# A change to a kernel

A Trainium2 kernel in raw Bass. Each change is traced through the code before it is run; then its result is given, and at the end why.

## The inputs

From the reference program:

~~~python
kernel_name = 'mk_flamingo_gated_d1_seqx_r4_4e5f4d'
~~~

The reference program's inputs, by name, type and shape:

~~~text
x: float32 [8, 256, 512]
ctx_2048: float32 [8, 256, 512]
mask_BxS2_bk0: bool [8, 256]
g_xattn: float32 [1]
g_ffn: float32 [1]
L0_ffn_w_router: float32 [8, 512]
L0_ffn_w_gate: float32 [8, 192, 512]
L0_ffn_w_up: float32 [8, 192, 512]
L0_ffn_w_down: float32 [8, 512, 192]
~~~

## The kernel

This version passes the check below. Parts that the changes do not touch are left out, as marked.

~~~python
import concourse.bass as bass
from concourse import mybir
from concourse.alu_op_type import AluOpType as ALU
from contextlib import ExitStack
B, S, D = 8, 256, 512
T = B * S
E, I = 8, 192
NTK = 16
EARLY = [(0, 0), (0, 1), (1, 0), (1, 1), (2, 0)]
NE = len(EARLY)
NR = 40
NT = NE + 39
NTP = NE + NR
NF = 2 * T // 128
KC = 4
DW = 520
NB = 5
NPAD = 2
OFF = 128 * NPAD
ROWS = OFF + T
NU = 5 * E
NST = 8
PRE = 15
WHEN = [3, 4, 5, 6, 6, 7, 8, 9, 10, 10, 11, 12, 13, 14, 15]
MORE = 6
SHIFT = 3
FIRST = [sum(e == f for f, _ in EARLY) for e in range(E)]
NXT = 7
EPS = 1e-5
SCALE = float(D) ** -0.5
RB = 5
AHEAD = 12
def flamingo(nc, x, ctxn, ctxt, mask, gates, wr, wgu, wd1, wd2, cst, cstb, out):
    fp32 = mybir.dt.float32
    f32r = mybir.dt.float32r
# ... lines 36 to 39 left out
    ACT = mybir.ActivationFunctionType
    AX = mybir.AxisListType
    x2s = nc.dram_tensor("x2s", [ROWS, DW], fp32, kind="Internal").ap()
    ctx = ExitStack()
    with ctx:
        def sb(name, shape, dt=fp32, where=None):
            return (where or ctx).enter_context(nc.sbuf_tensor(name, shape, dt))
        def pb(name):
            return ctx.enter_context(nc.psum_tensor(name, [128, 512], fp32))
        def sem(name):
            return ctx.enter_context(nc.semaphore(name))
# ... lines 51 to 57 left out
        CS = sb("CS", [128, 546 + NTP])
# ... lines 59 to 76 left out
        CB = sb("CB", [128, 272], bf16)
# ... lines 78 to 81 left out
        WR = sb("WR", [128, KC, E])
        WS = sb("WS", [128, 2, 512])
# ... lines 84 to 94 left out
        GB = sb("GB", [128, 10])
# ... lines 96 to 98 left out
        MS = sb("MS", [128, NTK, E], bf16)
        IXI = sb("IXI", [128, NTP], i32)
        ER = sb("ER", [1, NR], i32)
        EE = sb("EE", [1, E], i32)
        TF = sb("TF", [1, 39])
        TW = sb("TW", [1, 39])
        TN = sb("TN", [1, 3], i32)
        LN = sb("LN", [1, 2], i32)
# ... lines 107 to 112 left out
        X = sb("X", [128, NXT, DW], where=a)
        CX = sb("CX", [128, 2, 2, DW], where=a)
        P = sb("P", [128, 2, S], where=a)
        PT = sb("PT", [128, 2, 2, 128], where=a)
        Y2 = sb("Y2", [128, 2, D], where=a)
        CT = sb("CT", [128, 2, KC, S + E], where=a)
        XL = sb("XL", [128, D], where=a)
        XLT = sb("XLT", [128, 2, KC, 128], where=a)
        TA = sb("TA", [128, 2, 4, 128], f16, where=a)
        TB = sb("TB", [128, 2, 4, 128], f16, where=a)
        ioh = sb("ioh", [128, 128], f16, where=a)
        Z = sb("Z", [128, DW], where=a)
# ... lines 125 to 136 left out
        OH = sb("OH", [128, 2, 2, E], where=a)
# ... lines 138 to 151 left out
        Tsb = sb("Tsb", [128, 128], where=a)
# ... lines 153 to 155 left out
        NX = 6
        EJ = sb("EJ", [128, NR, E], where=b_)
        sb("gap0", [128, 2 * DW - NR * E], where=b_)
        SG = sb("SG", [128, 2, I], where=b_)
        H = sb("H", [128, 2, 256], where=b_)
# ... lines 161 to 166 left out
        YT = sb("YT", [128, NB, D], where=b_)
        XG = sb("XG", [128, NX, DW], where=b_)
        b_.close()
        A0, A1, S0, S1 = [pb(n) for n in ("A0", "A1", "S0", "S1")]
        PV = ctx.enter_context(nc.psum_tensor("PV", [128, 1024], fp32))
        PO, PL = PV[:, 0:512], PV[:, 512:1024]
        PC, PTB = pb("PC"), pb("PTB")
        SC = [S0, S1]
        HV = DW // 2
        V0 = 512 - HV
        CW = PC[:, 16:32]
        WM = PTB[:, 144:152]
        CN = PL[:, 0:8]
        CNE = PC[:, 48:56]
        IXE = PC[:, 32:32 + NE]
        IXR = PC[:, 64:64 + NR]
        ERP = PC[0:1, 128:128 + NR]
        def xbank(j):
            return A0 if j < NE else (A0, A1)[(j - NE) % 2]
        def hbank(j):
            return A1 if j < NE else (PC, PTB)[j % 2]
        def dbank(j):
            return PO if j < NE else (PO, PL)[j % 2]
# ... lines 190 to 212 left out
        s_sc = sem("s_sc")
# ... lines 214 to 228 left out
        s_cwp = sem("s_cwp")
# ... lines 230 to 241 left out
        s_tab = sem("s_tab")
        s_wh = sem("s_wh")
        s_wl = sem("s_wl")
# ... lines 245 to 252 left out
        s_tse = sem("s_tse")
# ... lines 254 to 262 left out
        s_g = [sem(f"s_g{i}") for i in range(NX)]
# ... lines 264 to 277 left out
        def part(u):
            return u // 5, u % 5
        def wunit(u):
            e, n = part(u)
            if n < 3:
                c = slice(1536 * e + 512 * n, 1536 * e + 512 * n + 512)
                return wgu[3 * e + n], WGlf[:, c].bitcast(fp32), WGhf[:, c], WGlf[:, c]
            if n == 4:
                return wd2[e], WS[:, e % 2, :], WD2[:, e, :], WD2[64:128, e, :]
            return wd1[e], WD1l[:, e, :].bitcast(fp32), WD1h[:, e, :], WD1l[:, e, :]
        def units(s):
            return [u for u in range(PRE) if WHEN[u] == s]
        def due(e):
            return 6 + SHIFT + 5 * (e - PRE // 5)
        def split(u):
            return (s_wl, u + 1) if u < PRE else (s_wd, u - PRE + 1)
        def loaded(u):
            return (s_ws[u % NST], 16 * (u // NST + 1)) if u < PRE else (s_wq[u - PRE], 16)
        def stored(k):
            return (s_so[k % 4], 16 * (k // 4 + 1)) if k < 12 else (s_so[k - 8], 16)
        STEPS = NTK + 5
        def tiles_of(eng):
            eng.wait_ge(s_ln, 1)
            return eng.value_load(LN[0:1, 0:1], min_val=NF - NE, max_val=NT - NE)
        def crowded(eng):
            return eng.value_load(LN[0:1, 1:2], min_val=0, max_val=1)
        def filled(eng, n, first, tile):
            for j in range(first, NF):
                tile(j)
            for g in range(NF, NT, 4):
                with ExitStack() as nest:
                    for j in range(g, min(g + 4, NT)):
                        nest.enter_context(eng.If(n > j - NE))
                        tile(j)
        def ending(eng, n, end, a=NF, b=NT):
            if a == b:
                end(a)
                return
            m = (a + b + 1) // 2
            with eng.If(n > m - 1 - NE):
                ending(eng, n, end, m, b)
            with eng.Else():
                ending(eng, n, end, a, m - 1)
        @block.sync
        def _(sp):
            def loadx(k):
                if k >= NXT:
                    sp.wait_ge(*stored(k - NXT))
                    sp.wait_ge(s_y2, k - NXT + 1)
                sp.dma_start(X[:, k % NXT, 0:D], x[k // 2][:, k % 2, :]).then_inc(s_x[k % NXT], 16)
            def loadct(b):
                if b >= 2:
                    sp.wait_ge(s_sc, 2 * (b - 1))
                sp.dma_start(CT[:, b % 2, :, 0:S], ctxt[b]).then_inc(s_ct[b % 2], 16)
            def loadcx(b):
                if b >= 2:
                    sp.wait_ge(s_pv, 2 * (b - 1))
                sp.dma_start(CX[:, b % 2, :, 0:D], ctxn[b]).then_inc(s_cx[b % 2], 16)
            def rows(to, k):
                return to[OFF + k // 2 * S:OFF + (k // 2 + 1) * S, :].rearrange("(p i) d -> p i d", i=2)[:, k % 2, :]
            def loadw(u):
                if NST <= u < PRE:
                    sp.wait_ge(s_wh, u - NST + 1)
                if part(u)[1] == 4 and u >= 10:
                    sp.wait_ge(*split(u - 10))
                if u > PRE + MORE:
                    sp.wait_ge(*loaded(u - 1))
                sp.dma_start(wunit(u)[1], wunit(u)[0]).then_inc(loaded(u)[0], 16)
# ... lines 346 to 361 left out
            for s in range(STEPS + 2):
# ... lines 363 to 380 left out
                if s >= 6 and s % 2 == 0 and (s - 6) // 2 < B:
                    b = (s - 6) // 2
                    sp.wait_ge(s_cb, b + 1)
                    sp.dma_start(x2s[OFF + b * S:OFF + (b + 1) * S, D:DW].rearrange("(p i) d -> p i d", i=2),
                                 comb[:, 2 * b:2 * b + 2, :]).then_inc(s_scb[b // RB], 16)
                for u in units(s + 2):
                    loadw(u)
                if s % 2 == 1 and 0 <= (s - 5) // 2 < MORE:
                    loadw(PRE + (s - 5) // 2)
            sp.wait_ge(s_g[NE], 16)
            for u in range(PRE + MORE, NU):
                loadw(u)
        @block.gpsimd
        def _(pool):
# ... lines 395 to 397 left out
            def settle():
                if last[0]:
                    pool.wait_ge(*last[0])
            def power(to, mv, k, by, s_out):
                last[0] = (s_out, k + 1)
                pool.tensor_tensor(out=to[:, k:k + 1], in0=mv[:, k, 1:2], in1=by, op=ALU.pow).then_inc(s_out, 1)
            def nbias(mv, k, rs, nb, s_out):
                settle()
                last[0] = (s_out, k + 1)
                pool.tensor_scalar(nb[:, k:k + 1], mv[:, k, 0:1], rs[:, k:k + 1], -1.0, ALU.mult, ALU.mult)\
                    .then_inc(s_out, 1)
            def ln1(k):
                pool.wait_ge(s_st1, k + 1)
                power(rs1, mv1, k, mhalf, s_rs1)
                nbias(mv1, k, rs1, nb1, s_nb1)
                power(sd1, mv1, k, half, s_sd1)
            def ln2(k):
                pool.wait_ge(s_st2, k + 1)
                power(rs2, mv2, k, mhalf, s_rs2)
                nbias(mv2, k, rs2, nb2, s_nb2)
            steps = [0]
            def step(ins):
                steps[0] += 1
                ins.then_inc(s_pd, 1)
                pool.wait_ge(s_pd, steps[0])
            def coefs(b):
                pool.wait_ge(s_e2, 2 * b + 2)
                pool.wait_ge(s_ms, b + 1)
                pool.tensor_scalar(cc[:, :, 0:1], e2[:, :, :], -0.5, 0.5, ALU.mult, ALU.add)
                step(pool.tensor_scalar(cc[:, :, 1:2], e2[:, :, :], 0.5, 0.5, ALU.mult, ALU.add))
                step(pool.tensor_tensor(out=pc[:, :, :, :], in0=OH[:, :, :, :],
                                        in1=cc[:, :, :].unsqueeze(3).to_broadcast([128, 2, 2, E]), op=ALU.mult))
                pool.tensor_tensor(out=comb[:, 2 * b:2 * b + 2, :], in0=pc[:, :, 0, :], in1=pc[:, :, 1, :],
                                   op=ALU.add).then_inc(s_cb, 1)
            ln1(0)
            ln1(1)
            for s in range(STEPS - 5):
                if 0 <= s - 3 < NTK:
                    ln2(s - 3)
                if s + 2 < NTK:
                    ln1(s + 2)
                if s >= 5 and s % 2 == 1:
                    coefs((s - 5) // 2)
            ln2(NTK - 3)
            def gather(j):
                known = x2s[0:OFF + RB * S, :] if j < NE else x2s
                if j >= NX:
                    pool.wait_ge(s_tx, j - NX + 1)
                    pool.wait_ge(s_cj, j - NX + 1)
                pool.indirect_dma_start(out=XG[:, j % NX, :], out_offset=None, in_=known,
                                        in_offset=bass.IndirectOffsetOnAxis(ap=IXI[:, j:j + 1], axis=0))\
                    .then_inc(s_g[j % NX], 16)
            def landed(n):
                for i in range(NB):
                    if (n + NB - 1 - i) // NB:
                        pool.wait_ge(s_add[i], 16 * ((n + NB - 1 - i) // NB))
            def fence(j):
                with pool.If((turns[(j - NE - 1) // 13] & (1 << (j - NE - 1) % 13)) != 0):
                    landed(j)
            def scatter(j):
                pool.wait_ge(s_y, j + 1)
                if j > NE:
                    fence(j)
                elif j == NE or j and EARLY[j][0] != EARLY[j - 1][0]:
                    landed(j)
                pool.indirect_dma_start(out=out, out_offset=bass.IndirectOffsetOnAxis(ap=IXI[:, j:j + 1], axis=0),
                                        in_=YT[:, j % NB, :], in_offset=None, compute_op=ALU.add)\
                    .then_inc(s_add[j % NB], 16)
            def coef(j):
                pool.wait_ge(s_g[j], 16)
                if j >= 4:
                    pool.wait_ge(s_y, j - 3)
                pool.tensor_scalar(cj[:, j % 4:j % 4 + 1], XG[:, j, D + EARLY[j][0]:D + EARLY[j][0] + 1],
                                   GB[:, 8:9], 1.0, ALU.mult, ALU.mult).then_inc(s_cj, 1)
            pool.wait_ge(s_ixi, 1)
            pool.wait_ge(s_sc, NTK)
            pool.wait_ge(s_cwp, B)
            pool.wait_ge(s_zd, 32 * NPAD)
            pool.wait_ge(s_sy[0], 16 * RB)
            pool.wait_ge(s_sy[1], 16 * RB)
            pool.wait_ge(s_scb[0], 16 * RB)
            for j in range(3):
                gather(j)
            ln2(NTK - 2)
            for j in range(3, NE):
                gather(j)
            ln2(NTK - 1)
            for j in range(4):
                coef(j)
            for k in range(8, NTK):
                pool.wait_ge(*stored(k))
            scatter(0)
# ... lines 490 to 494 left out
            pool.wait_ge(s_sy[1], 16 * 8)
            pool.wait_ge(s_scb[1], 16 * (B - RB))
            gather(NE)
            gather(NE + 1)
            scatter(2)
            gather(NE + 2)
            gather(NE + 3)
            scatter(3)
            gather(NE + 4)
            pool.wait_ge(s_tn, 1)
            turns = [pool.value_load(TN[0:1, g:g + 1], min_val=0, max_val=(1 << 13) - 1) for g in range(3)]
            live = tiles_of(pool)
            def tile(j):
                if j + NX < NT:
                    gather(j + NX)
                scatter(j)
            def end(n):
                for j in range(n, min(n + NX, NT)):
                    pool.wait_ge(s_g[j % NX], 16 * (j // NX + 1))
                landed(n)
            filled(pool, live, 4, tile)
            ending(pool, live, end)
        @block.scalar
        def _(act):
            act.wait_ge(s_m, 32)
            act.activation(gt[:, :], gr[:, :], ACT.Tanh).then_inc(s_gt, 1)
            def ev1(k):
                act.wait_ge(s_t1, k + 1)
                if k >= 2:
                    act.wait_ge(s_sc, k - 1)
                act.activation(XLT[:, k % 2, :, :], A0[:, :].rearrange("p (k c) -> p k c", k=KC), ACT.Copy,
                               scale=SCALE).then_inc(s_xt, 1)
            def exp(k):
                act.wait_ge(s_mx, k + 1)
                if k >= 2:
                    act.wait_ge(s_tp, k - 1)
                act.activation(P[:, k % 2, :], SC[k % 2][:, 0:S], ACT.Exp, bias=nmx[:, k:k + 1], scale=1.0,
                               accum_out=rsum[:, k:k + 1]).then_inc(s_ex, 1)
                act.wait_ge(s_sd1, k + 1)
                if k >= NXT:
                    act.wait_ge(s_lc, (k - NXT) // 2 + 1)
                act.activation(X[:, k % NXT, D:DW], SC[k % 2][:, S:S + E], ACT.Copy, scale=sd1[:, k:k + 1])\
                    .then_inc(s_xw, 1)
            def evp(k):
                act.wait_ge(s_tp, k + 1)
                if k == 0:
                    act.wait_ge(s_gbc, 1)
                if k >= 2:
                    act.wait_ge(s_pv, k - 1)
                act.activation(PT[:, k % 2, :, :], A1[:, 0:256].rearrange("p (k c) -> p k c", k=2),
                               ACT.Copy, scale=GB[:, k // 2:k // 2 + 1]).then_inc(s_pt, 1)
            def xln(k):
                act.wait_ge(s_nb1, k + 1)
                if k:
                    act.wait_ge(s_t1, k)
                act.activation(XL[:, :], X[:, k % NXT, 0:D], ACT.Identity, bias=nb1[:, k:k + 1],
                               scale=rs1[:, k:k + 1]).then_inc(s_xl, 1)
            def x2ln(k):
                act.wait_ge(s_nb2, k + 1)
                if k >= 2:
                    act.wait_ge(s_sy[k % 2], 16 * (k // 2))
                act.activation(Y2[:, k % 2, :], X[:, k % NXT, 0:D], ACT.Identity, bias=nb2[:, k:k + 1],
                               scale=rs2[:, k:k + 1]).then_inc(s_y2, 1)
            def cwcopy(b):
                act.wait_ge(s_cwp, b + 1)
                act.activation(CX[:, b % 2, :, D:DW], CW.rearrange("p (i e) -> p i e", i=2), ACT.Copy,
                               scale=SCALE).then_inc(s_cw, 1)
            def hi(u):
                act.wait_ge(*loaded(u))
                act.activation(wunit(u)[2], wunit(u)[1], ACT.Copy).then_inc(s_wh, 1)
            def half_gap(b):
                act.wait_ge(s_dd, b + 1)
                if b:
                    act.wait_ge(s_cb, b)
                act.wait_ge(s_rs2, 2 * b + 2)
                for i in range(2):
                    act.activation(e2[:, i, :], dd[:, i, :], ACT.Tanh, scale=rs2[:, 2 * b + i:2 * b + i + 1])\
                        .then_inc(s_e2, 1)
# ... lines 573 to 598 left out
            def rows():
                act.wait_ge(s_ejp, 1)
                act.wait_ge(*stored(14))
                act.activation(EJ[:, :, :], PL[:, 0:NR * E].rearrange("p (j e) -> p j e", e=E), ACT.Copy,
                               scale=GB[:, 8:9]).then_inc(s_ej, 1)
            def xhi(j):
                act.wait_ge(s_tx, j + 1)
                if j >= 2:
                    act.wait_ge(s_gu, j - 1)
                act.activation(XTh[:, j % 2, :, :], xbank(j)[:, :].rearrange("p (k c) -> p k c", k=KC),
                               ACT.Copy).then_inc(s_xh, 1)
            def silu(j):
                act.wait_ge(s_gu, j + 1)
                if j >= 2:
                    act.wait_ge(s_h, j - 1)
                act.activation(SG[:, j % 2, :], SC[j % 2][:, 0:I], ACT.Silu).then_inc(s_sg, 1)
            def hhi(j):
                act.wait_ge(s_th, j + 1)
                if j >= 2:
                    act.wait_ge(s_dn, j - 1)
                act.activation(HTh[:, j % 2, :, :], hbank(j)[:, 0:256].rearrange("p (k c) -> p k c", k=2),
                               ACT.Copy).then_inc(s_hh, 1)
            def yev(j):
                act.wait_ge(s_dn, j + 1)
                act.wait_ge(s_cj, j + 1)
                if j >= NB:
                    act.wait_ge(s_add[j % NB], 16 * (j // NB))
                act.activation(YT[:, j % NB, :], dbank(j)[:, :], ACT.Copy, scale=cj[:, j % 4:j % 4 + 1])\
                    .then_inc(s_y, 1)
# ... lines 628 to 636 left out
            for j in range(1, NE):
                silu(j)
                xhi(j + 1)
                if j == 3:
                    act.wait_ge(s_sy[0], 16 * 8)
                    act.wait_ge(s_sy[1], 16 * 8)
                yev(j - 1)
                hhi(j)
                if j >= SHIFT:
                    hi(PRE + j - SHIFT)
                if j == 3:
                    rows()
            live, crowd = tiles_of(act), crowded(act)
            with act.If(crowd != 0):
                for u in range(PRE + NE - SHIFT, NU):
                    hi(u)
            def tile(j):
                silu(j)
                if j + 1 < NT:
                    xhi(j + 1)
                yev(j - 1)
                hhi(j)
                if PRE + j - SHIFT < NU:
                    with act.If(crowd == 0):
                        hi(PRE + j - SHIFT)
            filled(act, live, NE, tile)
            ending(act, live, lambda n: yev(n - 1))
        @block.vector
        def _(dve):
            chain = [0]
            def link(ins):
                chain[0] += 1
                ins.then_inc(s_d, 1)
                dve.wait_ge(s_d, chain[0])
            dve.memset(MS[:, :, :], 0.0).then_inc(s_ms0, 1)
            for e in sorted({e for e, _ in EARLY}):
# ... lines 673 to 675 left out
            def mark(ins):
                chain[0] += 1
                ins.then_inc(s_d, 1)
                return chain[0]
            def need(n):
                dve.wait_ge(s_d, n)
            def stats(src, mv, k, s_out):
                n = mark(dve.bn_stats(st[:, k % 2, :], src))
                yield
                need(n)
                n = mark(dve.bn_aggr(mv[:, k, :], st[:, k % 2, :]))
                yield
                need(n)
                dve.tensor_scalar(mv[:, k, 1:2], mv[:, k, 1:2], EPS, None, ALU.add).then_inc(s_out, 1)
                yield
            def st1(k):
                dve.wait_ge(s_x[k % NXT], 16 * (k // NXT + 1))
                yield from stats(X[:, k % NXT, 0:D], mv1, k, s_st1)
            def rowmax(k):
                dve.wait_ge(s_sc, k + 1)
                dve.reduce_max(nmx[:, k:k + 1], SC[k % 2][:, 0:S], AX.X, negate=True).then_inc(s_mx, 1)
                yield
            done, scaled = {}, {}
            def norm(k):
                dve.wait_ge(s_ex, k + 1)
                done[k] = mark(dve.reciprocal(rinv[:, k:k + 1], rsum[:, k:k + 1]))
                yield
            def x2(k):
                need(done[k])
                dve.wait_ge(s_pv, k + 1)
                dve.wait_ge(s_xw, k + 1)
                xt = X[:, k % NXT, :]
                dve.scalar_tensor_tensor(out=xt, in0=PV[:, V0:V0 + DW], scalar=rinv[:, k:k + 1], in1=xt,
                                         op0=ALU.mult, op1=ALU.add).then_inc(s_x2, 1)
                yield
                dve.wait_ge(s_x2, k + 1)
                yield from stats(xt[:, 0:D], mv2, k, s_st2)
            def logits(b, i):
                return X[:, (2 * b + i) % NXT, D:DW]
            def top2(b):
                dve.wait_ge(s_x2, 2 * b + 2)
                for i in range(2):
                    n = mark(dve.max(out=mx[:, i, :], in_=logits(b, i)))
                    yield
                need(n)
                for i in range(2):
                    last = dve.max_index(out=ix[:, i, :], in_max=mx[:, i, :], in_values=logits(b, i))
                    if i == 0:
                        yield
                last.then_inc(s_lc, 1)
                yield
            def gap(b):
                if b:
                    dve.wait_ge(s_e2, 2 * b)
                dve.tensor_tensor(dd[:, :, :], mx[:, :, 1:2], mx[:, :, 0:1], ALU.subtract).then_inc(s_dd, 1)
                yield
            def ranks(b):
                dve.wait_ge(s_lc, b + 1)
                if b:
                    dve.wait_ge(s_cb, b)
                n = mark(dve.tensor_tensor(OH[:, :, :, :], io8,
                                           ix[:, :, 0:2].unsqueeze(3).to_broadcast([128, 2, 2, E]), ALU.is_equal))
                yield
                need(n)
                dve.tensor_tensor(MS[:, 2 * b:2 * b + 2, :], OH[:, :, 0, :], OH[:, :, 1, :], ALU.add).then_inc(s_ms, 1)
                yield
                if b == RB - 1:
                    dve.wait_ge(s_ms, RB)
                    n = mark(dve.reduce_sum(Rf[:, :], MS[:, 0:2 * RB, :].rearrange("p t e -> p e t"), AX.X))
                    yield
                    need(n)
                    dve.tensor_copy(Rn[:, :], Rf[:, :]).then_inc(s_rn, 1)
                    yield
            def slots(b):
                dve.wait_ge(s_cum, b + 1)
                ins = dve.tensor_tensor(pr[:, :, :, :], OH[:, :, :, :],
                                        PC[:, 0:16].rearrange("p (i e) -> p i e", i=2).unsqueeze(2)
                                        .to_broadcast([128, 2, 2, E]), ALU.mult)
                if b == RB - 1:
                    n = mark(ins)
                    yield
                    dve.tensor_tensor(cne[:, :], lim, CNE, ALU.subtract).then_inc(s_cr, 1)
                    yield
                    dve.wait_ge(s_cr, b + 1)
                    dve.scalar_tensor_tensor(out=Rn[:, :], in0=cne[:, :], scalar=0.0, in1=Rf[:, :],
                                             op0=ALU.max, op1=ALU.add).then_inc(s_rn, 1)
                    yield
                    need(n)
                else:
                    ins.then_inc(s_cr, 1)
                    yield
                    dve.wait_ge(s_cr, b + 1)
                n = mark(dve.reduce_sum(sl[:, :, :], pr[:, :, :, :], AX.X))
                yield
                need(n)
                n = mark(dve.tensor_scalar(Qi[:, :, :], sl[:, :, :], 1.0 / 128, -0.49609375, ALU.mult, ALU.add))
                yield
                need(n)
                n = mark(dve.scalar_tensor_tensor(out=rr[:, b % 2, :, :], in0=Qi[:, :, :], scalar=-128.0, in1=sl[:, :, :],
                                                  op0=ALU.mult, op1=ALU.add))
                yield
                scaled[b] = n
                if b == B - 1:
                    return
                yield from heads(b)
            def heads(b):
                if b >= 2:
                    dve.wait_ge(s_tab, b - 1)
                else:
                    dve.wait_ge(s_ioh, 1)
                need(scaled[b])
                dve.tensor_tensor(TA[:, b % 2, :, :], ioh[:, :].unsqueeze(1).to_broadcast([128, 4, 128]),
                                  Qi[:, :, :].rearrange("p i k -> p (i k)").unsqueeze(2).to_broadcast([128, 4, 128]),
                                  ALU.is_equal)
                yield
            def hits(b):
                need(scaled[b])
                for i in range(2):
                    for k in range(2):
                        dve.tensor_scalar(TB[:, b % 2, 2 * i + k, :], ioh[:, :], rr[:, b % 2, i, k:k + 1],
                                          tv[:, 2 * b + i:2 * b + i + 1], ALU.is_equal, ALU.mult).then_inc(s_oh, 1)
                        yield
            def coefs(b):
                dve.wait_ge(s_e2, 2 * b + 2)
                dve.wait_ge(s_cb, b)
                dve.tensor_scalar(cc[:, :, 0:1], e2[:, :, :], -0.5, 0.5, ALU.mult, ALU.add)
                yield
                n = mark(dve.tensor_scalar(cc[:, :, 1:2], e2[:, :, :], 0.5, 0.5, ALU.mult, ALU.add))
                yield
                need(n)
                n = mark(dve.tensor_tensor(pc[:, :, :, :], OH[:, :, :, :],
                                           cc[:, :, :].unsqueeze(3).to_broadcast([128, 2, 2, E]), ALU.mult))
                yield
                need(n)
                dve.tensor_tensor(comb[:, 2 * b:2 * b + 2, :], pc[:, :, 0, :], pc[:, :, 1, :], ALU.add)\
                    .then_inc(s_cb, 1)
                yield
            def tiles():
                dve.wait_ge(s_cnt, 1)
                n = mark(dve.tensor_scalar(nti[:, :], CN, 1.0 / 128, 0.49609375, ALU.mult, ALU.add))
                yield
                need(n)
                n = mark(dve.tensor_tensor(ntf[:, :], nti[:, :], nfirst, ALU.subtract))
                yield
                need(n)
                n = mark(dve.tensor_tensor(pn[:, :, :], lte, ntf[:, :].unsqueeze(1).to_broadcast([128, 2, E]),
                                           ALU.mult))
                yield
                need(n)
                n = mark(dve.reduce_sum(sv[:, :], pn[:, :, :], AX.X))
                yield
                need(n)
                n = mark(dve.tensor_scalar(bad[:, :], sv[:, 1:2], lq, 1000.0, ALU.is_le, ALU.mult))
                yield
                need(n)
                n = mark(dve.scalar_tensor_tensor(out=jq[:, :], in0=sv[:, 0:1], scalar=lq, in1=bad[:, :],
                                                  op0=ALU.add, op1=ALU.add))
                yield
                need(n)
                dve.tensor_scalar(sel[:, :], io40, jq[:, 0:1], None, ALU.is_equal).then_inc(s_sel, 1)
                yield
            def lo(u):
                dve.wait_ge(s_wh, u + 1)
                _, raw, hi, low = wunit(u)
                p = slice(64, 128) if part(u)[1] == 4 else slice(0, 128)
                dve.tensor_tensor(low, raw[p], hi[p].bitcast(fp32), ALU.subtract).then_inc(split(u)[0], 1)
            def braid(p, q):
                for _ in p:
                    next(q, None)
                    yield
                yield from q
            def queue(*parts):
                for p in parts:
                    yield from p
# ... lines 850 to 865 left out
            for i in range(2):
                dve.tensor_scalar(CT[:, i, :, S:S + E], WR[:, :, :], 0.5 / SCALE, None, ALU.mult).then_inc(s_wrc, 1)
            def run(*parts):
                for _ in queue(*parts):
                    pass
            run(rowmax(0))
            dve.wait_ge(s_gb, 1)
            dve.tensor_copy(GB[:, :], A1[:, 0:10]).then_inc(s_gbc, 1)
            run(st1(2), norm(0), st1(3))
            run(rowmax(1), st1(4))
            for s in range(3, 2 * B):
                main, side, after = [], [norm(s - 2)], []
                if 0 <= s - 3 < NTK:
                    main.append(x2(s - 3))
                if s + 2 < NTK:
                    main.append(st1(s + 2))
                if s >= 5 and s % 2 == 1:
                    after.append(slots((s - 5) // 2))
                if s >= 6 and s % 2 == 0:
                    side.append(hits((s - 6) // 2))
                if s >= 4 and s % 2 == 0:
                    side.append(top2((s - 4) // 2))
                    after.append(ranks((s - 4) // 2))
                    after.append(gap((s - 4) // 2))
                run(braid(queue(*main), queue(*side)))
                run(rowmax(s - 1))
                run(*after)
                for u in units(s - 1):
                    lo(u)
            def index(src, p, q):
                link(dve.scalar_tensor_tensor(out=zz[:, 0:q - p], in0=src, scalar=0.0, in1=padr[:, p:q],
                                              op0=ALU.is_equal, op1=ALU.mult))
                dve.scalar_tensor_tensor(out=IXI[:, p:q], in0=src, scalar=float(OFF + T), in1=zz[:, 0:q - p],
                                         op0=ALU.add, op1=ALU.add).then_inc(s_ixi, 1)
            def xlo(j):
                dve.wait_ge(s_xh, j + 1)
                dve.tensor_tensor(XTl[:, j % 2, :, :], xbank(j)[:, :].rearrange("p (k c) -> p k c", k=KC),
                                  XTh[:, j % 2, :, :].bitcast(fp32), ALU.subtract).then_inc(s_xlo, 1)
            def mul(j):
                dve.wait_ge(s_sg, j + 1)
                if j >= 2:
                    dve.wait_ge(s_th, j - 1)
                dve.tensor_tensor(H[:, j % 2, 0:I], SG[:, j % 2, :], SC[j % 2][:, I:2 * I], ALU.mult)
                dve.tensor_tensor(H[:, j % 2, I:256], SG[:, j % 2, 128:I], SC[j % 2][:, I + 128:2 * I], ALU.mult)\
                    .then_inc(s_h, 1)
            def hlo(j):
                dve.wait_ge(s_hh, j + 1)
                dve.tensor_tensor(HTl[:, j % 2, :, :],
                                  hbank(j)[:, 0:256].rearrange("p (k c) -> p k c", k=2),
                                  HTh[:, j % 2, :, :].bitcast(fp32), ALU.subtract).then_inc(s_hl, 1)
            def coef(j):
                if j >= 4:
                    dve.wait_ge(s_y, j - 3)
                link(dve.tensor_tensor(cj8[:, j % 2, :], XG[:, j % NX, D:DW], EJ[:, j - NE, :], ALU.mult))
                dve.reduce_sum(cj[:, j % 4:j % 4 + 1], cj8[:, j % 2, :], AX.X).then_inc(s_cj, 1)
            for u in units(2 * B - 1):
                lo(u)
            dve.wait_ge(s_tab, RB)
            dve.tensor_copy(Tsb[:, :], PTB[:, 0:128]).then_inc(s_tse, 1)
            run(braid(x2(NTK - 3), top2(B - 2)))
            dve.wait_ge(s_ixe, 1)
            index(IXE, 0, NE)
            run(rowmax(NTK - 1), norm(NTK - 2), ranks(B - 2), gap(B - 2), hits(B - 3), norm(NTK - 1))
            run(braid(x2(NTK - 2), slots(B - 2)), coefs(B - 2))
            last = x2(NTK - 1)
            next(last)
            run(top2(B - 1), ranks(B - 1))
            xlo(0)
            next(last)
            run(braid(slots(B - 1), queue(last, gap(B - 1))))
            for k in range(9, 13):
                dve.wait_ge(*stored(k))
            dve.wait_ge(s_y2, 13)
            mul(0)
            xlo(1)
            run(hits(B - 2))
            hlo(0)
            run(heads(B - 1))
            mul(1)
            xlo(2)
            run(braid(hits(B - 1), coefs(B - 1)))
            hlo(1)
            mul(2)
            run(tiles())
            dve.wait_ge(s_tab, B)
            dve.tensor_copy(Tsb[:, :], PTB[:, 0:128]).then_inc(s_sel, 1)
            xlo(3)
            hlo(2)
            dve.wait_ge(s_ixp, 1)
            index(IXR, NE, NTP)
            dve.tensor_copy(ER[:, :], ERP).then_inc(s_er, 1)
            dve.wait_ge(s_sel, 1)
            dve.tensor_tensor(selE[:, :, :], sel[:, :].unsqueeze(2).to_broadcast([128, NR, E]),
                              eq8.unsqueeze(1).to_broadcast([128, NR, E]), ALU.mult).then_inc(s_sel, 1)
            mul(3)
            xlo(4)
            dve.wait_ge(s_er, 1)
            link(dve.tensor_tensor(TF[:, :], ER[:, 1:NR], ER[:, 0:NR - 1], ALU.not_equal))
            link(dve.tensor_tensor(TW[:, :], TF[:, :], bit[0:1, :], ALU.mult))
            link(dve.reduce_sum(TF[:, 0:3], TW[:, :].rearrange("p (g b) -> p g b", g=3), AX.X))
            dve.tensor_copy(TN[:, :], TF[:, 0:3]).then_inc(s_tn, 1)
            dve.reduce_sum(lnf[:, 0:1], ntf[0:1, :], AX.X)
            link(dve.tensor_tensor(lat[:, :], ER[:, due(PRE // 5) - 1 - NE:due(E - 1) - NE:5], io40[0:1, PRE // 5:E],
                                   ALU.is_ge))
            link(dve.reduce_max(lnf[:, 1:2], lat[:, :], AX.X))
            dve.tensor_copy(LN[:, :], lnf[:, :]).then_inc(s_ln, 1)
            hlo(3)
            lo(PRE)
            mul(4)
            xlo(5)
            hlo(4)
            lo(PRE + 1)
            dve.wait_ge(s_ej, 1)
            dve.wait_ge(s_cj, NE)
            live, crowd = tiles_of(dve), crowded(dve)
            with dve.If(crowd != 0):
                for u in range(PRE + NE - SHIFT, NU):
                    lo(u)
            def tile(j):
                mul(j)
                if j + 1 < NT:
                    xlo(j + 1)
                dve.wait_ge(s_g[j % NX], 16 * (j // NX + 1))
                coef(j)
                hlo(j)
                if PRE + j - SHIFT < NU:
                    with dve.If(crowd == 0):
                        lo(PRE + j - SHIFT)
            filled(dve, live, NE, tile)
        @block.tensor
        def _(pe):
            def warm(n, m=CB[:, 0:128]):
                for _ in range(n):
                    pe.matmul(S0[:, 0:128], m, m, start=True, stop=True)
            def t1(k):
                pe.wait_ge(s_xl, k + 1)
                if k:
                    pe.wait_ge(s_xt, k)
                for c in range(KC):
                    m = pe.transpose(A0[:, 128 * c:128 * c + 128], XL[:, 128 * c:128 * c + 128], ident)
                m.then_inc(s_t1, 1)
            def tp(k):
                pe.wait_ge(s_ex, k + 1)
                if k:
                    pe.wait_ge(s_pt, k)
                else:
                    pe.wait_ge(s_gbc, 1)
                for c in range(2):
                    m = pe.transpose(A1[:, 128 * c:128 * c + 128],
                                     P[:, k % 2, 128 * c:128 * c + 128], ident)
                m.then_inc(s_tp, 1)
            def score(k):
# ... lines 1018 to 1025 left out
                for c in range(KC):
                    m = pe.matmul(o, XLT[:, k % 2, c, :], CT[:, b % 2, c, :],
                                  start=False, stop=(c == KC - 1))
                m.then_inc(s_sc, 1)
            def pv(k):
                b = k // 2
# ... lines 1032 to 1041 left out
            def cxw(b):
                pe.wait_ge(s_ct[b % 2], 16 * (b // 2 + 1))
                if b >= 3:
                    pe.wait_ge(s_cr, b - 2)
                for i in range(2):
                    for c in range(KC):
                        m = pe.matmul(CW[:, E * i:E * i + E], CT[:, b % 2, c, 128 * i:128 * i + 128],
                                      CT[:, b % 2, c, S:S + E], start=(c == 0), stop=(c == KC - 1))
                m.then_inc(s_cwp, 1)
            def cum(b):
                pe.wait_ge(s_ms, b + 1)
                if b:
                    pe.wait_ge(s_cr, b)
                pe.wait_ge(s_cw, min(b + 3, B))
                if b == RB - 1:
                    pe.wait_ge(s_rn, 1)
                    pe.matmul(CNE, onesb, Rn[:, :], start=True, stop=True)
                if b >= RB:
                    pe.wait_ge(s_rn, 2)
                if b == B - 2:
                    pe.wait_ge(s_ixi, 1)
                o = PC[:, 0:16]
                pe.matmul(o, tri, MS[:, 2 * b:2 * b + 2, :].rearrange("p t e -> p (t e)"), start=True, stop=False)
                pe.matmul(o, onesb, ebr.unsqueeze(1).to_broadcast([128, 2, E]), start=False, stop=False)
                for t in range(2 * RB if b >= RB else 0, 2 * b):
                    pe.matmul(o, onesb, MS[:, t:t + 1, :].to_broadcast([128, 2, E]), start=False, stop=False)
                if b >= RB:
                    pe.matmul(o, onesb, Rn[:, :].unsqueeze(1).to_broadcast([128, 2, E]), start=False, stop=False)
                pe.matmul(PC[:, 8:16], onesb, MS[:, 2 * b, :], start=False, stop=True).then_inc(s_cum, 1)
            def tab(b):
                for n in range(4):
                    pe.wait_ge(s_oh, 4 * b + n + 1)
                    m = pe.matmul(PTB[:, 0:128], TA[:, b % 2, n, :], TB[:, b % 2, n, :], start=(b == 0 and n == 0),
                                  stop=(b in (RB - 1, B - 1) and n == 3), skip_group_check=(b >= RB))
                m.then_inc(s_tab, 1)
            zeros = MS[:, :, :].rearrange("p t e -> p (t e)")
            pe.wait_ge(s_ms0, 1)
            warm(50, zeros)
            pe.wait_ge(s_c, 16)
            for s in range(NTK + 2):
# ... lines 1082 to 1101 left out
                if s == NTK:
                    pe.wait_ge(s_tse, 1)
                    pe.wait_ge(s_cr, B - 2)
                    pe.wait_ge(s_cw, B)
                    pe.matmul(IXE, Tsb[:, :], pick, start=True, stop=True).then_inc(s_ixe, 1)
                if 0 <= s - 1 < NTK:
                    score(s - 1)
# ... lines 1109 to 1114 left out
                    cum((s - 5) // 2)
                if 0 <= s - 2 < NTK:
                    pv(s - 2)
                if s == 2 * B + 1:
                    tab(B - 3)
                if s >= 6 and s % 2 == 0 and (s - 6) // 2 < B - 3:
                    tab((s - 6) // 2)
                if s >= 2 and s % 2 == 0 and s // 2 < B:
                    cxw(s // 2)
            pe.wait_ge(s_wl, PRE)
            pe.wait_ge(s_ee, len({e for e, _ in EARLY}))
            def counts():
                cum(B - 1)
                pe.wait_ge(s_x2, NTK)
                for t in range(2 * RB, 2 * B):
                    pe.matmul(CN, onesb, MS[:, t, :], start=(t == 2 * RB), stop=False)
                pe.matmul(CN, onesb, Rn[:, :], start=False, stop=True).then_inc(s_cnt, 1)
            def index():
                pe.wait_ge(s_cr, B)
                pe.wait_ge(s_sel, 2)
                pe.matmul(ERP, eq, sel[:, :], start=True, stop=True)
                pe.matmul(IXR, Tsb[:, :], sel[:, :], start=True, stop=True).then_inc(s_ixp, 1)
            def owners():
                pe.wait_ge(s_sel, 3)
                pe.matmul(PL[:, 0:NR * E], onesb, selE[:, :, :].rearrange("p j e -> p (j e)"), start=True, stop=True)\
                    .then_inc(s_ejp, 1)
            def expert(j):
                return pe.value_load(ER[0:1, j - NE:j - NE + 1], min_val=0, max_val=E - 1)
            def tx(j):
                pe.wait_ge(s_g[j % NX], 16 * (j // NX + 1))
                if j <= NE:
                    pe.wait_ge(s_xt, NTK)
# ... lines 1147 to 1156 left out
            def gu(j, e, then=None):
                if j >= 2:
                    pe.wait_ge(s_h, j - 1)
                else:
                    pe.wait_ge(s_xw, NTK)
                o = SC[j % 2][:, 0:2 * I]
                pe.wait_ge(s_xh, j + 1)
                for c in range(KC):
                    pe.matmul(o, XTh[:, j % 2, c, :], WGh[:, e, c, :], start=(c == 0), stop=False)
                    pe.matmul(o, XTh[:, j % 2, c, :], WGl[:, e, c, :], start=False, stop=False)
                if then:
                    then()
                pe.wait_ge(s_xlo, j + 1)
                for c in range(KC):
                    m = pe.matmul(o, XTl[:, j % 2, c, :], WGh[:, e, c, :], start=False, stop=(c == KC - 1))
                m.then_inc(s_gu, 1)
            def th(j):
                pe.wait_ge(s_h, j + 1)
                if j < NE:
                    pe.wait_ge(s_pt, NTK)
                    if j:
                        pe.wait_ge(s_hl, j)
                elif j >= NE + 2:
                    pe.wait_ge(s_hl, j - 1)
                o = hbank(j)
                for c in range(2):
                    m = pe.transpose(o[:, 128 * c:128 * c + 128], H[:, j % 2, 128 * c:128 * c + 128], ident)
                m.then_inc(s_th, 1)
            def down(j, e):
                o = dbank(j)[:, :]
                if j < NE:
                    pe.wait_ge(s_x2, NTK)
                    if j:
                        pe.wait_ge(s_y, j)
                elif j == NE:
                    pe.wait_ge(s_ej, 1)
                else:
                    pe.wait_ge(s_y, j - 1)
                pe.wait_ge(s_hh, j + 1)
                pe.matmul(o, HTh[:, j % 2, 0, :], WD1h[:, e, :], start=True, stop=False)
                pe.matmul(o, HTh[:, j % 2, 0, :], WD1l[:, e, :], start=False, stop=False)
                pe.matmul(o, HTh[:, j % 2, 1, :], WD2[:, e, :], start=False, stop=False)
                pe.wait_ge(s_hl, j + 1)
                pe.matmul(o, HTl[:, j % 2, 0, :], WD1h[:, e, :], start=False, stop=False)
                pe.matmul(o, HTl[:, j % 2, 1, :], WD2[:, e, :], start=False, stop=True)\
                    .then_inc(s_dn, 1)
            firsts = {e: bass.ds(pe.value_load(EE[0:1, e:e + 1], min_val=0, max_val=E - 1), 1)
                      for e in sorted({e for e, _ in EARLY})}
            def first(j):
                return firsts[EARLY[j][0]]
            tx(0)
            pe.wait_ge(s_xw, NTK)
            warm(8)
            gu(0, first(0), counts)
            tx(1)
            th(0)
            gu(1, first(1))
            tx(2)
            tab(B - 2)
            down(0, first(0))
            th(1)
            gu(2, first(2))
            tx(3)
            tab(B - 1)
            down(1, first(1))
            th(2)
            gu(3, first(3), index)
            tx(4)
            down(2, first(2))
            th(3)
            owners()
            gu(4, first(4))
            pe.wait_ge(s_er, 1)
            own = {j: first(j) for j in range(NE)}
            own[NE] = bass.ds(expert(NE), 1)
            tx(NE)
            down(3, first(3))
            th(4)
            pe.wait_ge(s_ixi, 2)
            def tile(j):
                if j in [due(e) for e in range(PRE // 5, E)]:
                    pe.wait_ge(s_wd, j - 1 - SHIFT)
                gu(j, own[j])
                if j + 1 < NF:
                    own[j + 1] = bass.ds(expert(j + 1), 1)
                if 0 <= j - AHEAD < NT - NF:
                    own[NF + j - AHEAD] = bass.ds(expert(NF + j - AHEAD), 1)
                if j + 1 < NT:
                    tx(j + 1)
                down(j - 1, own[j - 1])
                th(j)
            early = AHEAD + NT - NF
            for j in range(NE, early):
                tile(j)
            live = tiles_of(pe)
            filled(pe, live, early, tile)
            ending(pe, live, lambda n: down(n - 1, own[n - 1]))
def _consts():
    import numpy as np
    c = np.zeros((128, 546 + NTP), np.float32)
    p = np.arange(128)
    c[:, 0:128] = np.eye(128)
    c[:, 128:256] = p[None, :]
    for k in range(16):
        c[:, 256 + k] = (k // 2) * 256 + 2 * p + k % 2 - 2048
    c[:, 272:304] = np.tile(np.arange(8), 4)[None, :]
    c[:, 320:328] = np.arange(8)[None, :] < (p // 16)[:, None]
    c[:, 328:336] = np.arange(8)[None, :] == (p // 16)[:, None]
    rank = p % 16 - np.array(FIRST)[p // 16]
    c[:, 336] = np.where(rank >= 0, rank, 5000)
    c[:, 337] = p // 16
    c[:, 338] = p
    c[:, 339] = 0.5
    c[:, 341] = -0.5
    c[:, 342:382] = np.arange(40)[None, :]
    c[:, 382:446] = 1.0
    c[:, 546:546 + NTP] = p[:, None] + 128 * (np.arange(NTP) % NPAD)[None, :] - OFF - T
    c[:, 525:533] = -1e6
    c[0, 525:533] = 128 * np.array(FIRST)
    c[:, 533:541] = np.array(FIRST)[None, :]
    for j, (e, q) in enumerate(EARLY):
        c[16 * e + q, 541 + j] = 1.0
    c[:, 486:525] = 2.0 ** (np.arange(39) % 13)[None, :]
    return c
def kernel(**inputs):
# ... lines 1282 to 1311 left out
    for name, v in arrays.items():
        feed[f"in_{name}"] = v
        args.append(nc.dram_tensor(f"in_{name}", v.shape, mybir.dt.from_np(v.dtype), kind="ExternalInput").ap())
    args.append(nc.dram_tensor("out_0", (ROWS, D), mybir.dt.float32, kind="ExternalOutput").ap())
# ... lines 1316 to 1319 left out
~~~

## The check

Each version is built for the chip and then run in the instruction-level simulator with its race detector on. The run must end, and the outputs must be finite and agree with the reference within bounds. A version can fail by a data race, a semaphore race, a deadlock, NaN or inf, wrong values, a read of memory that it has not written, or a refusal by the build. The simulator fills memory that was never written with NaN and refuses most reads of bytes that still belong to an earlier tile.

## Change 1, to the kernel above

~~~diff
--- before.py
+++ after.py
@@ -23,6 +23,7 @@
 PRE = 15
 WHEN = [3, 4, 5, 6, 6, 7, 8, 9, 10, 10, 11, 12, 13, 14, 15]
 MORE = 6
+LATE = PRE - 2
 SHIFT = 3
 FIRST = [sum(e == f for f, _ in EARLY) for e in range(E)]
 NXT = 7
@@ -301,23 +302,16 @@
             return eng.value_load(LN[0:1, 0:1], min_val=NF - NE, max_val=NT - NE)
         def crowded(eng):
             return eng.value_load(LN[0:1, 1:2], min_val=0, max_val=1)
-        def filled(eng, n, first, tile):
+        def filled(eng, n, first, tile, end):
             for j in range(first, NF):
                 tile(j)
-            for g in range(NF, NT, 4):
-                with ExitStack() as nest:
-                    for j in range(g, min(g + 4, NT)):
-                        nest.enter_context(eng.If(n > j - NE))
-                        tile(j)
-        def ending(eng, n, end, a=NF, b=NT):
-            if a == b:
-                end(a)
-                return
-            m = (a + b + 1) // 2
-            with eng.If(n > m - 1 - NE):
-                ending(eng, n, end, m, b)
-            with eng.Else():
-                ending(eng, n, end, a, m - 1)
+            with ExitStack() as nest:
+                for j in range(NF, NT):
+                    with eng.If(n < j + 1 - NE):
+                        end(j)
+                    nest.enter_context(eng.Else())
+                    tile(j)
+                end(NT)
         @block.sync
         def _(sp):
             def loadx(k):
@@ -438,7 +432,6 @@
                     ln1(s + 2)
                 if s >= 5 and s % 2 == 1:
                     coefs((s - 5) // 2)
-            ln2(NTK - 3)
             def gather(j):
                 known = x2s[0:OFF + RB * S, :] if j < NE else x2s
                 if j >= NX:
@@ -470,14 +463,18 @@
                 pool.tensor_scalar(cj[:, j % 4:j % 4 + 1], XG[:, j, D + EARLY[j][0]:D + EARLY[j][0] + 1],
                                    GB[:, 8:9], 1.0, ALU.mult, ALU.mult).then_inc(s_cj, 1)
             pool.wait_ge(s_ixi, 1)
-            pool.wait_ge(s_sc, NTK)
-            pool.wait_ge(s_cwp, B)
+            pool.wait_ge(s_sc, NTK - 2)
+            pool.wait_ge(s_cwp, B - 1)
             pool.wait_ge(s_zd, 32 * NPAD)
             pool.wait_ge(s_sy[0], 16 * RB)
             pool.wait_ge(s_sy[1], 16 * RB)
             pool.wait_ge(s_scb[0], 16 * RB)
-            for j in range(3):
-                gather(j)
+            gather(0)
+            ln2(NTK - 3)
+            pool.wait_ge(s_sc, NTK)
+            pool.wait_ge(s_cwp, B)
+            gather(1)
+            gather(2)
             ln2(NTK - 2)
             for j in range(3, NE):
                 gather(j)
@@ -505,15 +502,13 @@
             turns = [pool.value_load(TN[0:1, g:g + 1], min_val=0, max_val=(1 << 13) - 1) for g in range(3)]
             live = tiles_of(pool)
             def tile(j):
-                if j + NX < NT:
+                if j + NX < NF:
                     gather(j + NX)
+                elif j + NX < NT:
+                    with pool.If(live > j + NX - NE):
+                        gather(j + NX)
                 scatter(j)
-            def end(n):
-                for j in range(n, min(n + NX, NT)):
-                    pool.wait_ge(s_g[j % NX], 16 * (j // NX + 1))
-                landed(n)
-            filled(pool, live, 4, tile)
-            ending(pool, live, end)
+            filled(pool, live, 4, tile, landed)
         @block.scalar
         def _(act):
             act.wait_ge(s_m, 32)
@@ -659,8 +654,7 @@
                 if PRE + j - SHIFT < NU:
                     with act.If(crowd == 0):
                         hi(PRE + j - SHIFT)
-            filled(act, live, NE, tile)
-            ending(act, live, lambda n: yev(n - 1))
+            filled(act, live, NE, tile, lambda n: yev(n - 1))
         @block.vector
         def _(dve):
             chain = [0]
@@ -889,9 +883,13 @@
                     after.append(gap((s - 4) // 2))
                 run(braid(queue(*main), queue(*side)))
                 run(rowmax(s - 1))
+                if s == 2 * B - 1:
+                    dve.wait_ge(s_tab, RB)
+                    dve.tensor_copy(Tsb[:, :], PTB[:, 0:128]).then_inc(s_tse, 1)
                 run(*after)
                 for u in units(s - 1):
-                    lo(u)
+                    if u < LATE:
+                        lo(u)
             def index(src, p, q):
                 link(dve.scalar_tensor_tensor(out=zz[:, 0:q - p], in0=src, scalar=0.0, in1=padr[:, p:q],
                                               op0=ALU.is_equal, op1=ALU.mult))
@@ -918,13 +916,9 @@
                     dve.wait_ge(s_y, j - 3)
                 link(dve.tensor_tensor(cj8[:, j % 2, :], XG[:, j % NX, D:DW], EJ[:, j - NE, :], ALU.mult))
                 dve.reduce_sum(cj[:, j % 4:j % 4 + 1], cj8[:, j % 2, :], AX.X).then_inc(s_cj, 1)
-            for u in units(2 * B - 1):
-                lo(u)
-            dve.wait_ge(s_tab, RB)
-            dve.tensor_copy(Tsb[:, :], PTB[:, 0:128]).then_inc(s_tse, 1)
-            run(braid(x2(NTK - 3), top2(B - 2)))
             dve.wait_ge(s_ixe, 1)
             index(IXE, 0, NE)
+            run(braid(x2(NTK - 3), top2(B - 2)))
             run(rowmax(NTK - 1), norm(NTK - 2), ranks(B - 2), gap(B - 2), hits(B - 3), norm(NTK - 1))
             run(braid(x2(NTK - 2), slots(B - 2)), coefs(B - 2))
             last = x2(NTK - 1)
@@ -945,6 +939,8 @@
             xlo(2)
             run(braid(hits(B - 1), coefs(B - 1)))
             hlo(1)
+            for u in range(LATE, PRE):
+                lo(u)
             mul(2)
             run(tiles())
             dve.wait_ge(s_tab, B)
@@ -970,14 +966,15 @@
             link(dve.reduce_max(lnf[:, 1:2], lat[:, :], AX.X))
             dve.tensor_copy(LN[:, :], lnf[:, :]).then_inc(s_ln, 1)
             hlo(3)
+            live = tiles_of(dve)
+            mul(4)
             lo(PRE)
-            mul(4)
             xlo(5)
+            crowd = crowded(dve)
             hlo(4)
             lo(PRE + 1)
             dve.wait_ge(s_ej, 1)
             dve.wait_ge(s_cj, NE)
-            live, crowd = tiles_of(dve), crowded(dve)
             with dve.If(crowd != 0):
                 for u in range(PRE + NE - SHIFT, NU):
                     lo(u)
@@ -991,7 +988,12 @@
                 if PRE + j - SHIFT < NU:
                     with dve.If(crowd == 0):
                         lo(PRE + j - SHIFT)
-            filled(dve, live, NE, tile)
+            for j in range(NE, NF):
+                tile(j)
+            with ExitStack() as nest:
+                for j in range(NF, NT):
+                    nest.enter_context(dve.If(live > j - NE))
+                    tile(j)
         @block.tensor
         def _(pe):
             def warm(n, m=CB[:, 0:128]):
@@ -1121,7 +1123,7 @@
                     tab((s - 6) // 2)
                 if s >= 2 and s % 2 == 0 and s // 2 < B:
                     cxw(s // 2)
-            pe.wait_ge(s_wl, PRE)
+            pe.wait_ge(s_wl, 10)
             pe.wait_ge(s_ee, len({e for e, _ in EARLY}))
             def counts():
                 cum(B - 1)
@@ -1225,6 +1227,7 @@
             down(2, first(2))
             th(3)
             owners()
+            pe.wait_ge(s_wl, PRE)
             gu(4, first(4))
             pe.wait_ge(s_er, 1)
             own = {j: first(j) for j in range(NE)}
@@ -1249,8 +1252,7 @@
             for j in range(NE, early):
                 tile(j)
             live = tiles_of(pe)
-            filled(pe, live, early, tile)
-            ending(pe, live, lambda n: down(n - 1, own[n - 1]))
+            filled(pe, live, early, tile, lambda n: down(n - 1, own[n - 1]))
 def _consts():
     import numpy as np
     c = np.zeros((128, 546 + NTP), np.float32)
~~~

### Trace

Step 1. Hunks in order.
- `LATE = PRE - 2` = 13.
- `filled` gains `end`. From j = NF it becomes a chain of `If(n < j+1-NE): end(j)` / `Else: tile(j)`, and `ending` is gone.
- Pool: `ln2(NTK - 3)` moves behind `gather(0)`. That gather now waits for s_sc 14 and s_cwp 7, where it waited for 16 and 8. It touches XG slot 0, s_g[0], s_st2 and s_rs2.
- Pool `tile`: a gather of index NF or above is guarded by `live > j + NX - NE`. The wait loop over s_g in `end` is gone and `landed` remains.
- ACT: the ending is passed to `filled`.
- DVE: the `Tsb` copy (reads PTB, increments s_tse) moves into s = 15. `lo` for units 13 and 14 moves behind `hlo(1)`. `index(IXE, 0, NE)` moves ahead of x2(13).
- DVE: the LN loads are split around `mul(4)` and `xlo(5)`, and its tail becomes nested Ifs.
- PE: s_wl 10 is awaited at the head and PRE before `gu(4)`. Its ending is passed to `filled`.

Step 2. The new `filled`, by hand. NF = 2*2048/128 = 32, NE = 5, NT = 44. Let N = live + NE be the number of tiles. At j = 32 and live = 27, `27 < 28` holds and `end(32)` runs, with nothing nested after it. For live = 31, N = 36: tiles 32 to 35 run in the Else arms, then at j = 36 `31 < 32` gives `end(36)`. For live = 39, no If is taken, tile(43) runs, then `end(NT)`. Each `Else` is entered directly after its If has closed. The chain runs exactly the tiles below N, as the old guard `n > j - NE` did, and ends once. This closes.

Step 3. Early Tsb copy on DVE. Can `dve.wait_ge(s_tab, RB)` at s = 15 be met? PE runs tab(4) at its s = 14 (`(14-6)//2 = 4 < 5`). tab(4) needs s_oh 20, and hits(4) runs in DVE's s = 14. It is met. PE's next printed write of PTB columns 0 to 127 is tab(5) at s = 17, after `pe.wait_ge(s_tse, 1)` at s = 16. WM, also in PTB, is used only in left-out lines, so nothing more is claimed for that bank.

Step 4. `index(IXE)` ahead of x2(13). Could PE need x2(13) before it issues IXE? IXE stands at s = 16, before score(15) and pv(14). The work before it includes pv(13), whose waits are left out. The previous reader of PV is x2(12), done in DVE's s = 15. IXE also waits for s_cr 6 from slots(5), run in s = 15 after cum(5), and for s_cw 8 from ACT's cwcopy(7), which follows cxw(7) at s = 14. The printed waits show no cycle.

Step 5. Pool reorder. gather(0) precedes ln2(13), which waits for s_st2 14 from x2(13), now behind the DVE index. Pool waits for s_ixi 1, which comes earlier on DVE, so the orders agree. gather(0) overwrites some of the earlier phase's buffers. The s_sc 14 and s_cwp 7 waits finish the readers of CT[:, 0] for batch 6, scores 12 and 13 and cxw(6). XG's exact offset depends on allocations left out, so which bytes slot 0 covers cannot be formed.

Step 6. Deferred units 13 and 14. Who reads them first? Both belong to expert 2, and EARLY[4] = (2, 0) is the first early tile of that expert. Gate, up and down for tile 4 come after `pe.wait_ge(s_wl, PRE)`. Tiles 0 to 3 use experts 0 and 1, units 0 to 9, covered by s_wl 10. DVE increments s_wl in unit order, unit 13 then unit 14, which brings it to 15. Unit 24 reuses WS[0] of unit 14 and SP waits for `split(14)` = (s_wl, 15). The two `lo` calls depend on ACT's s_wh, and no printed PE wait ahead of them needs s_wl 15. Closed on the printed lines.

Step 7. LN reads on DVE. `live = tiles_of(dve)` waits for s_ln 1, incremented by the copy just issued on DVE. `crowded` comes after it on the same engine and reads LN[0:1, 1:2], written by that copy. Closed.

Step 8. The guarded gathers. Which gathers does Pool now issue? Before tile 4 it has issued 0 to 9. `tile(j)` issues j+6 unconditionally for j+6 < 32, so up to 31. Beyond that, index g = j+6 is issued only if `live > g - NE`, that is g < N. So gathers 0 to N-1 are issued and gather(N) is not, since `live > N - NE` reads live > live. For N = 32, g = 32 is not below NF and is refused as well.

Step 9. Does anything still consume gather(N)? PE's `tile` is unchanged: `if j + 1 < NT: tx(j + 1)`. Its last executed trip is j = N-1, which calls tx(N) whenever N < 44. tx opens with `pe.wait_ge(s_g[j % NX], 16 * (j // NX + 1))`. Take N = 36: slot 0 must reach 16*7 = 112. Gathers 0, 6, 12, 18, 24 and 30 give 6*16 = 96, and gather(36) is skipped because 31 > 31 is false. Take N = 32: slot 2 must reach 96, while gathers 2, 8, 14, 20 and 26 give 80. Only `gather` increments s_g in the printed code, and the left-out lines of tx come after its opening wait.

Step 10. Is the lookahead also unguarded elsewhere? ACT: `if j + 1 < NT: xhi(j + 1)`, waiting for s_tx N+1. DVE: `xlo(j + 1)`, waiting for s_xh N+1. Both hang behind PE's tx(N). PE in tile(N-1) never reaches down(N-2) or th(N-1). ACT stops in xhi(N) before yev(N-2), so s_y does not reach N-1 and Pool waits in scatter(N-2). The old code issued gather(N) from tile(N-6), and its ending waited for the surplus gathers. The removed surplus was partly in use.

Step 11. Could N be 44 and spare it? N is the sum of per-expert ceilings of 4096 assignments in blocks of 128, at most 32 + 7 = 39 without padding. Padding enters only through `lim - CNE` when an early expert lacks rows in the first five batches. That would need fewer than 256 of 2560 assignments for expert 0 or 1, or fewer than 128 for expert 2, where an even share is 320. Drawn inputs should give N near 36. `max_val` 39 for live is only a bound.

Step 12. Weighing. The PTB and XG overlap questions rest on lines left out and show no fault. The missing gather(N) is certain on every schedule for N < 44: PE waits for ever on s_g[N % 6], with ACT, DVE and Pool behind it. The forecast is a hang at the tail.

Verdict before the run: it deadlocks (chance of passing: 3 in 100).

### Result

The version deadlocked.

~~~text
DeadlockException: Deadlock detected!
simulate(): machine quiescent with 6 timeline(s) still parked — deadlock:
  Core 0: ACT waits for PE, PE waits for PL, PL waits for ACT.
  The program has branches, so an instruction said to be still to come may never run.
  Core 0: ACT is stuck at I-2574 (EventSemaphore, just before kernel.py:603): s_tx (Sem227) is 36 and must be >= 37. PE I-8070 (Matmult, kernel.py:1156) would add 1, but comes 4 instructions after I-8066, where PE is stuck; 7 more instructions would add to it.
  Core 0: PE is stuck at I-8066 (EventSemaphore, just before kernel.py:1156): s_g0 (Sem221) is 96 and must be >= 112. PL I-1311 (DMACopy, kernel.py:440) would add 16, but comes 30 instructions after I-1253, where PL is stuck.
  Core 0: PL is stuck at I-1253 (RegisterAlu, just after kernel.py:440): s_y (Sem238) is 34 and must be >= 35. ACT I-2579 (Activation, kernel.py:621) would add 1, but comes 3 instructions after I-2574, where ACT is stuck; 17 more instructions would add to it.
  Core 0: DVE is stuck at I-4091 (TensorTensor, kernel.py:900): s_xh (Sem228) is 36 and must be >= 37. ACT I-2575 (Activation, kernel.py:603) would add 1, but comes 1 instruction after I-2574, where ACT is stuck; 7 more instructions would add to it.
  Core 0: SP is stuck at I-8898 (EventSemaphore, just after kernel.py:339): barrier_Pool_Activation_PE_DVE_SP_release (Sem97) is 0 and must be >= 1. PL I-8901 (EventSemaphore) would add 4, but comes 126 instructions after I-1253, where PL is stuck.
~~~

## Trying a fix

Steps 8 and 9 found this: PE's s_g0 at 96, needing 112, and ACT's s_tx at 36, needing 37, give N = 36 with gather(36) skipped. Pool must issue gathers 0 to N; its guard alone set this off, while tx, xhi and xlo kept their lookahead.

~~~diff
--- before.py
+++ after.py
@@ -503,8 +503,8 @@
             live = tiles_of(pool)
             def tile(j):
-                if j + NX < NF:
+                if j + NX <= NF:
                     gather(j + NX)
                 elif j + NX < NT:
-                    with pool.If(live > j + NX - NE):
+                    with pool.If(live > j + NX - 1 - NE):
                         gather(j + NX)
                 scatter(j)
~~~

gather(32) becomes unconditional, and a later gather g runs when g is at most N, so every tx(N) finds its row: 31 > 30 admits gather(36), giving s_g0 its 112. PE's wait covers that last transfer, so Pool's ending needs none. XG reuse keeps its s_tx and s_cj waits. The remaining risk is a fault hidden in the new tail or ending, although the simulator already passed the reordered head. Chance of passing: 90 in 100.

The patched version passed the check.

The run confirms that the tail now ends at the drawn count, N = 36; other counts rest on the code, and the patched version was not run on a chip. The patch cures the fault. It gives up one skipped transfer: `gather(N)`, where N is below 44, still fetches a tile of rows that no live tile uses, while the other surplus gathers stay removed. The other place to mend is the lookahead of `tx`, `xhi` and `xlo`, all three together.

## Why change 1 failed

The rule comes from the kernel's code: a producer's guard must reach as far as its consumers' lookahead. Each executed `tile(j)` on PE with j + 1 below NT calls `tx(j + 1)`, so the last one needs one gather beyond the live count. Before the change Pool gathered j + NX wherever that was below NT, without asking the count, so that gather was always issued.

A chip would hang too (not run): the Trainium skill's page on debugging hangs lists unsatisfiable semaphore waits as a cause.

The trace in hindsight. Steps 8 and 9 decided it, and step 10 followed the stall through the other engines correctly. Step 11's guess of N near 36 rested on how the inputs are distributed; the run confirms it. The XG bytes in step 5 and pv(13)'s waits in step 4 rest on left-out lines. That the patched version passes with those reorderings unchanged settles those two doubts for the check, not for the chip.

To carry over. When a prefetch is narrowed to the live count, find the last executed iteration of every consumer and check whether its lookahead still waits for an item past the count; either the producer's guard must reach as far as that wait, or the lookahead must be narrowed with it in every consumer.
